# A change to a kernel

A Trainium2 kernel in raw Bass. Each change is traced through the code before it is run; then its result is given, and at the end why.

## The inputs

From the reference program:

~~~python
kernel_name = 'mk_vit_tower_d1_tok_img2048_r4_05d85d'
~~~

The reference program's inputs, by name, type and shape:

~~~text
x: float32 [32, 64, 64, 2]
L0_tok_A: float32 [64, 64, 64, 2]
L0_tok_B: float32 [64, 64, 2]
L0_tok_log_dt: float32 [64, 1]
L0_attn_wq: float32 [512, 512]
L0_attn_wk: float32 [512, 512]
L0_attn_wv: float32 [512, 512]
L0_attn_wo: float32 [512, 512]
L0_attn_fq1_w: float32 [32, 32]
L0_attn_fq1_b: float32 [32]
L0_attn_fq2_w: float32 [32, 32]
L0_attn_fq2_b: float32 [32]
L0_attn_fk1_w: float32 [32, 32]
L0_attn_fk1_b: float32 [32]
L0_attn_fk2_w: float32 [32, 32]
L0_attn_fk2_b: float32 [32]
L0_attn_norm_w: float32 [32]
L0_ffn_gate_w: float32 [512, 32]
L0_ffn_w_gate: float32 [32, 512, 192]
L0_ffn_w_up: float32 [32, 512, 192]
L0_ffn_w_down: float32 [32, 192, 512]
~~~

## The kernel

This version passes the check below. Parts that the changes do not touch are left out, as marked.

~~~python
import concourse.bass as bass
from concourse import mybir
from contextlib import ExitStack
def s4_attention_moe_tower(
    nc: bass.Bass,
    a_rows: bass.AP,
    a_cols: bass.AP,
    b_col: bass.AP,
    c_col: bass.AP,
    log_dt: bass.AP,
    wq_t: bass.AP,
    wk_t: bass.AP,
    wv_t: bass.AP,
    wo_t: bass.AP,
    feat_t: bass.AP,
    feat_b: bass.AP,
    norm_w: bass.AP,
    gate_w: bass.AP,
    w_in: bass.AP,
    w_down: bass.AP,
    out: bass.AP,
):
# ... lines 23 to 25 left out
    ALU = mybir.AluOpType
    ACT = mybir.ActivationFunctionType
    AX = mybir.AxisListType.X
    ds = bass.ds
    HEADS, NST, CH, L = 64, 64, 32, 512
    T, D = CH * HEADS, L
    KC = D // 128
    DK, NH = 32, 16
    CHUNK = HEADS
    HPC = 128 // DK
    E, TOPK = 32, 8
    CAP = 2 * (T * TOPK // E)
    SUBS, HPS = 4, 4
    HPI = SUBS * HPS
    K_TURNS = HEADS // HPI
    TPG = 4
    GT = TPG * 128
    GROUPS = T // GT
    INTER = 192
    GU = 2 * INTER
    WROW = KC * GU + D
    WSLOT = WROW + D
    WSLOTS = 4
    TPE = CAP // 128
    COLS = E * TPE
    NB = 8
    TILES = -(-(T * TOPK // 128 + E - 1) // NB) * NB
    XROW = D + E
    EPS = 1e-5
    SCALE = float(DK) ** -0.5
    ctx = ExitStack()
    with ctx:
        def sb(name, shape, dt=fp32):
            return ctx.enter_context(nc.sbuf_tensor(name, shape, dt))
        def sem(name):
            return ctx.enter_context(nc.semaphore(name))
        def sems(name, n):
            return [sem(f"{name}{i}") for i in range(n)]
        psum = [ctx.enter_context(nc.psum_tensor(f"bank{i}", [128, 512], fp32)) for i in range(8)]
        h0_dram = nc.dram_tensor("h0_dram", [CH, HEADS, KC, 128], fp32, kind="Internal").ap()
        h0_tok = h0_dram.rearrange("c h b l -> (c h) (b l)")
        x_dram = nc.dram_tensor("x_dram", [T + 128, XROW], fp32, kind="Internal").ap()
        slot_dram = nc.dram_tensor("slot_dram", [128 * COLS, 1], i32, kind="Internal").ap()
# ... lines 69 to 73 left out
        head_mean = sb("head_mean", [128, 128])
        woT = sb("woT", [128, KC, D])
        gwT = sb("gwT", [128, KC, E])
        blk = sb("blk", [128, 4, 128])
        fb = sb("fb", [128, 4])
        fbs = sb("fbs", [128, 1])
# ... lines 80 to 86 left out
        bcol = sb("bcol", [128, HEADS])
        carry = sb("carry", [128, E])
        epsc = sb("epsc", [128, 1])
        spare = sb("spare", [128, 2])
        zrow = sb("zrow", [128, XROW])
        e8 = sb("e8", [128, TPG, E], i32)
        tok = sb("tok", [128, TPG], i32)
# ... lines 94 to 111 left out
        until_i = sb("until_i", [1, E], i32)
        wts_sb = sb("wts_sb", [128, WSLOTS * WSLOT])
        idxc = [sb(f"idxc{i}", [128, 1], u32) for i in range(NB)]
        REGION = 27 * 1024 + 128
        region = sb("region", [128, REGION])
        used = [0]
        def carve(*shape):
            n = 1
            for s in shape:
                n *= s
            a = region[:, used[0]:used[0] + n]
            used[0] += n
            assert used[0] <= REGION, used[0]
            names = "abcd"[:len(shape)]
            if len(shape) == 1:
                return a
            spec = f"p ({' '.join(names)}) -> p {' '.join(names)}"
            return a.rearrange(spec, **{k: v for k, v in zip(names[1:], shape[1:])})
        RX = carve(HPI, 256)
        TY = carve(HPI, 256)
# ... lines 132 to 138 left out
        used[0] = 0
        xn = carve(TPG, D)
        xT = carve(KC, GT)
        qb = carve(KC, GT)
        kb = carve(KC, GT)
        vb = carve(TPG, D)
        at_f1 = used[0]
        f1 = carve(2, GT)
        at_sT = used[0]
        sT = carve(TPG, HPC, KC, CHUNK)
        at_sq = used[0]
        sq = carve(2, GT)
        rt = carve(2, GT)
        end_sq = used[0]
        oT = carve(2, 2, KC, 128)
        end_oT = used[0]
        used[0] = at_f1
        ob = carve(2, GT)
        used[0] = at_sT
        xT2 = carve(KC, GT)
        used[0] = at_sq
        xn2 = carve(TPG, D)
        assert used[0] == end_sq
        used[0] = end_oT
        wqT = carve(KC, D)
        wkT = carve(KC, D)
        wvT = carve(KC, D)
        bst = carve(TPG, 6)
# ... lines 167 to 188 left out
        used[0] = 0
# ... lines 190 to 214 left out
        a_own = sem("a_own")
# ... lines 216 to 218 left out
        a_sq = sem("a_sq")
        a_on = sem("a_on")
# ... lines 221 to 223 left out
        a_xst = sem("a_xst")
# ... lines 225 to 245 left out
        NKR = 7
        Y1 = KR0 + NKR
        FIN = Y1 + 3
        LEVELS = FIN + 1
        SQUARES = [lv for lv in range(Y1) if lv != PL]
        TURNED = range(Y1 - 1)
# ... lines 252 to 256 left out
        def numbered(steps):
            return {step: n + 1 for n, step in enumerate(steps)}
        M_EV = numbered([(kind, lv) for kind, lv, u in k_order if u == 0])
        R_EV = [("x", -1)]
# ... lines 261 to 263 left out
        R_EV = numbered(R_EV + [("x", FIN)])
        T_EV = []
# ... lines 266 to 268 left out
        T_EV = numbered(T_EV + [("y", Y1 + i) for i in range(3)])
        NM_EV, NR_EV, NT_EV = len(M_EV), len(R_EV), len(T_EV)
        C_W2 = 3 * HPC + 2
        T_DVE = 14
        def gathered(t, u):
            return 16 * (t // NB + 1) if isinstance(t, int) else (16 // NB) * (t - u) + 16
        def heads_of(u):
            return range(u * HPS, (u + 1) * HPS)
        def sub(u):
            return slice(u * HPS, (u + 1) * HPS)
        PAIRS = TPG // 2
        last_products = [f"P.{j}" for j in range(1, TPG)]
        experts_in = [f"T2.{k}" for k in range(KC)] + ["LG"]
        def s_units(j):
            return [f"S.{j}.{i}" for i in range(HPC)]
        def attention_units(before):
            units = [f"T1.{k}" for k in range(KC)] + ["Q.0"]
            units += last_products if before else []
            units += ["Q.1", "Q.2", "Q.3", "K.0", "K.1", "K.2"]
            units += experts_in if before else []
            units += ["K.3"]
            for m in range(KC):
                units += [f"FQ1.{m}", f"FQ2.{m}", f"FK1.{m}", f"FK2.{m}"]
            units += ["V.0", "V.1"]
            units += ["POS"] if before else []
            units += ["V.2", "V.3"]
            units += s_units(0) + s_units(1) + s_units(2) + ["O.0.0", "O.0.1"] + s_units(3)
            units += ["N.0.0", "N.0.1", "O.1.0", "O.1.1", "P.0", "N.1.0", "N.1.1"]
            return units
        class Part:
            def __init__(self, units, before, group):
                self.units, self.before, self.group = units, before, group
                self.at, self.uses = {}, [0] * 8
                for n, name in enumerate(units):
                    self.at[name] = (n % 8, self.uses[n % 8])
                    self.uses[n % 8] += 1
            def count(self, name, g):
                b, c = self.at[name]
                return b, (g - self.group) * self.uses[b] + self.before[b] + c
            def after(self, runs):
                return [x + runs * y for x, y in zip(self.before, self.uses)]
        a_first = Part(attention_units(False), [0] * 8, 0)
        a_group = Part(attention_units(True), a_first.after(1), 1)
        a_last = Part(last_products + experts_in + ["POS"], a_group.after(GROUPS - 1), GROUPS)
        @block.sync
        def _(sp):
            sp.dma_start(dtb[:, :], log_dt[0, :].partition_broadcast(128)).then_inc(c_in, 16)
            sp.dma_start(bcol[:, :], b_col).then_inc(c_in, 16)
            def load_expert(e, slot):
                at = slot * WSLOT
                src = w_in[e] if isinstance(e, int) else w_in[ds(e, 1)].rearrange("a p n -> (a p) n")
                low = w_down[e] if isinstance(e, int) else w_down[ds(e, 1)].rearrange("a p n -> (a p) n")
                sp.dma_start(wts_sb[:, at:at + WROW], src).then_inc(f_win, 16)
                sp.dma_start(wts_sb[0:64, at + WROW:at + WSLOT], low).then_inc(f_win, 16)
            def load_turn(t):
                hs = ds(t * HPI, HPI) if not isinstance(t, int) else slice(t * HPI, (t + 1) * HPI)
                sp.dma_start(st_rlo, a_rows[:, hs, :]).then_inc(k_in, 16)
                sp.dma_start(st_rhi[0:64], a_rows[64:128, hs, :]).then_inc(k_in, 16)
                sp.dma_start(st_rhi[64:128], a_rows[0:64, hs, :]).then_inc(k_in, 16)
                sp.dma_start(st_tlo, a_cols[:, hs, :]).then_inc(k_in, 16)
                sp.dma_start(st_thi[0:64], a_cols[64:128, hs, :]).then_inc(k_in, 16)
                sp.dma_start(st_thi[64:128], a_cols[0:64, hs, :]).then_inc(k_in, 16)
                sp.dma_start(st_c, c_col[:, hs, :]).then_inc(k_in, 16)
            def store_turn(t):
                for u in range(SUBS):
                    sp.wait_ge(k_r[u], t * NR_EV + NR_EV)
                hs = ds(t * HPI, HPI) if not isinstance(t, int) else slice(t * HPI, (t + 1) * HPI)
                for b in range(KC):
                    sp.dma_start(h0_dram[:, hs, b, :], k_rows[32 * b:32 * b + 32]).then_inc(k_out, 16)
# ... lines 338 to 343 left out
            for i in range(HPC):
                r = slice(DK * i, DK * (i + 1))
                sp.dma_start(blk[r, :, r], feat_t).then_inc(c_w2, 16)
                sp.dma_start(fb[r, :], feat_b).then_inc(c_w2, 16)
                sp.dma_start(nwc[r, :], norm_w).then_inc(c_w2, 16)
            sp.dma_start(woT[:, :, :], wo_t).then_inc(c_w2, 16)
# ... lines 350 to 393 left out
            def link(ins):
                own[0] += 1
                ins.then_inc(c_poolx, 1)
                pool.wait_ge(c_poolx, own[0])
# ... lines 398 to 405 left out
            def first_t(it):
                pool.wait_ge(k_in, 112 * it + 112)
                for u in range(SUBS):
                    pool.wait_ge(k_mm[u], it * NM_EV + 1)
                    def dts(x, n):
                        return x[:, ds(it * HPI + u * HPS, HPS)].unsqueeze(2).to_broadcast([128, HPS, n])
                    pool.tensor_tensor(TY[:, sub(u), 0:64], st_tlo[:, sub(u), :], dts(hdn, NST), ALU.mult)
                    pool.tensor_tensor(TY[:, sub(u), 64:128], st_thi[:, sub(u), :], dts(hd, NST), ALU.mult)
                    pool.tensor_tensor(TY[:, sub(u), 128:160], st_c[:, sub(u), :], dts(hdn, CH), ALU.mult)\
                        .then_inc(k_ti[u], 1)
# ... lines 416 to 458 left out
            def gather(t, u):
                col = pool.value_load(step_i[1:2, ds(t, 1)], min_val=0, max_val=COLS)
                pool.tensor_copy(idxc[u][:, :], slots[:, ds(col, 1)].bitcast(u32)).then_inc(f_idx, 1)
                pool.wait_ge(f_idx, 1)
                pool.sem_inc(f_idx, -1)
                pool.indirect_dma_start(
                    out=xg[u], out_offset=None, in_=x_dram,
                    in_offset=bass.IndirectOffsetOnAxis(ap=idxc[u][:, 0:1], axis=0)).then_inc(f_xg[u], 16)
            def add_rows(t, u):
                pool.wait_ge(f_ye, t + 3)
                pool.sem_inc(p_seen, 1)
                pool.indirect_dma_start(
                    out=out, out_offset=bass.IndirectOffsetOnAxis(ap=idxc[u][:, 0:1], axis=0),
                    in_=ysb[u % 2], in_offset=None, compute_op=ALU.add).then_inc(f_scat, 16)
            def added(t):
                pool.wait_ge(f_scat, 16 * t + 16)
                pool.sem_inc(f_done, 1)
            for t in range(NB - 1):
                gather(t, t)
            def step(t, u):
                add_rows(t, u)
                if not isinstance(t, int) or t + NB - 1 < TILES:
                    gather(t + NB - 1, (u + NB - 1) % NB)
                added(t)
# ... lines 483 to 488 left out
        def _(pe):
# ... lines 490 to 536 left out
            def attention(part, g):
                def bank(name):
                    b, n = part.count(name, g)
                    pe.wait_ge(a_free[b], n + 1)
                    return psum[b]
                def filled(ins, name):
                    ins.then_inc(a_full[part.at[name][0]], 1)
                def taken(name):
                    b, n = part.count(name, g)
                    pe.wait_ge(a_free[b], n + 2)
                def all_taken(names):
                    for name in {part.at[name][0]: name for name in names}.values():
                        taken(name)
                for name in part.units:
# ... lines 551 to 563 left out
                    elif kind in ("Q", "K"):
                        m = ix[0]
                        wt = wqT if kind == "Q" else wkT
                        for k in range(KC):
                            if kind == "Q" and m == 0:
                                taken(f"T1.{k}")
                            last = pe.matmul(ps[:, :], wt[:, k, m * 128:(m + 1) * 128], xT[:, k, :],
                                             start=(k == 0), stop=(k == KC - 1))
                    elif kind == "V":
                        j = ix[0]
# ... lines 574 to 576 left out
                    elif kind in ("FQ1", "FQ2", "FK1", "FK2"):
                        m = ix[0]
                        src = qb if kind[1] == "Q" else kb
                        if kind[2] == "1":
                            taken(f"{kind[1]}.{m}")
                        f = (0 if kind[1] == "Q" else 2) + int(kind[2]) - 1
                        last = pe.matmul(ps[:, :], blk[:, f, :], src[:, m, :], start=True, stop=True)
                    elif kind == "S":
                        j, i = ix
                        r = slice(DK * i, DK * i + DK)
# ... lines 587 to 593 left out
                                                 kb[r, m, c], qb[r, m, c], start=True, stop=True,
                                                 tile_position=(DK * i, q * CHUNK))
                    elif kind == "O":
                        pair, q = ix
                        rows = slice(q * CHUNK, (q + 1) * CHUNK)
                        for jj in range(2):
                            j = 2 * pair + jj
                            all_taken([f"V.{j}"] + s_units(j))
                            pe.sem_inc(pe_seen, 1)
                            for m in range(KC):
                                c = (jj * KC + m) * CHUNK
                                for i in range(HPC):
                                    h = HPC * m + i
                                    last = pe.matmul(ps[DK * i:DK * (i + 1), c:c + CHUNK],
                                                     vb[rows, j, h * DK:(h + 1) * DK], sT[rows, j, i, m, :],
                                                     start=True, stop=True, tile_position=(q * CHUNK, DK * i))
                    elif kind == "N":
                        n = 2 * ix[0] + ix[1]
                        pe.wait_ge(a_sq, 2 * PAIRS * g + n + 1)
                        last = pe.matmul(ps[:, :], head_mean[:, :], sq[:, ix[1], :], start=True, stop=True)
                    elif kind == "P":
                        j = ix[0]
                        if j == 0:
                            pe.wait_ge(a_on, 2 * PAIRS * g + 2)
                        else:
                            pe.wait_ge(a_on, 2 * PAIRS * (g - 1) + 2 * (j // 2) + 2)
                        for k in range(KC):
                            last = pe.matmul(ps[:, :], oT[:, j // 2, j % 2, k, :], woT[:, k, :],
                                             start=(k == 0), stop=(k == KC - 1))
                    elif kind == "LG":
                        for j in range(TPG):
# ... lines 625 to 642 left out
            pe.wait_ge(t_dve, 1)
            pe.matmul(psum[0][0:E, 0:128], carry[:, :], ones[:, :], start=True, stop=True).then_inc(t_pe, 1)
            pe.wait_ge(t_dve, 3)
            pe.matmul(psum[1][:, 0:2 * E], ntc[:, :], ui[:, :, :].rearrange("p a b -> p (a b)"),
                      start=True, stop=True).then_inc(t_pe, 1)
            pe.wait_ge(t_dve, 10)
            pe.transpose(psum[2][0:2, 0:128], step_t[:, 0, :], ident[:, :])
            pe.transpose(psum[2][0:2, 128:256], step_t[:, 1, :], ident[:, :]).then_inc(t_pe, 1)
            for x in (f_xtf, f_gu, f_htf, f_y):
                pe.sem_inc(x, 2)
            pe.wait_ge(t_dve, T_DVE)
            def turn_inputs(t, u):
                pe.wait_ge(f_xg[u], gathered(t, u))
                pe.wait_ge(f_xt, t + 1)
                ps = psum[u % 2]
                for k in range(KC):
                    last = pe.transpose(ps[:, k * 128:(k + 1) * 128], xg[u][:, k * 128:(k + 1) * 128], ident[:, :])
                last.then_inc(f_xtf, 1)
            def expert_of(t):
                e = pe.value_load(step_i[0:1, ds(t, 1)], min_val=0, max_val=E - 1)
                return e, weights_of(t)
            def weights_of(t):
                return pe.value_load(woff_i[0:1, ds(t, 1)], min_val=0, max_val=(WSLOTS - 1) * WSLOT)
            def gate_up(t, u, e, at):
                pe.wait_ge(f_win, 32 * e + 32)
                pe.wait_ge(f_xt, t + 3)
                pe.wait_ge(f_h, t + 1)
                ps = psum[2 + u % 2]
                for k in range(KC):
                    last = pe.matmul(ps[:, 0:GU], xgT[u % 2][:, k, :], wts_sb[:, ds(at + k * GU, GU)],
                                     start=(k == 0), stop=(k == KC - 1))
                last.then_inc(f_gu, 1)
            def turn_products(t, u):
                pe.wait_ge(f_h, t + 3)
                pe.wait_ge(f_ht, t + 1)
                ps = psum[4 + u % 2]
                pe.transpose(ps[:, 0:128], hg[u % 2][:, 0:128], ident[:, :])
                pe.transpose(ps[0:64, 128:256], hg[u % 2][:, 128:192], ident[:, :]).then_inc(f_htf, 1)
            def down(t, u, at):
                pe.wait_ge(f_ht, t + 3)
                pe.wait_ge(f_ye, t + 1)
                ps = psum[6 + u % 2]
                pe.matmul(ps[:, :], hT[u % 2][:, 0, :], wts_sb[:, ds(at + KC * GU, D)], start=True, stop=False)
                pe.matmul(ps[:, :], hT[u % 2][0:64, 1, :], wts_sb[0:64, ds(at + WROW, D)], start=False, stop=True)\
                    .then_inc(f_y, 1)
# ... lines 688 to 714 left out
        def _(act):
            act.wait_ge(c_in, 32)
            act.activation(hd[:, :], dtb[:, :], ACT.Exp).then_inc(c_exp, 1)
            with act.Fori(0, K_TURNS) as it:
                for n in range(FIN * SUBS + 2):
                    lv, u = (n - 2) // SUBS, (n - 2) % SUBS
                    if n >= 2 and lv in TURNED:
                        beta = psum[2 * u + 1][:, :].rearrange("p (q n) -> p q n", q=HPS)
                        act.wait_ge(k_mm[u], it * NM_EV + M_EV["tr", lv] + 1)
                        act.activation(TY[:, sub(u), 0:128], beta[:, :, :], ACT.Copy).then_inc(k_t[u], 1)
                    lv, u = n // SUBS, n % SUBS
                    if lv in SQUARES:
# ... lines 727 to 729 left out
                    elif Y1 <= lv < FIN:
                        beta = psum[2 * u + 1][:, :].rearrange("p (q n) -> p q n", q=HPS)
                        c = 128 + CH * (lv - Y1 + 1)
                        act.wait_ge(k_mm[u], it * NM_EV + M_EV["mm", lv] + 1)
                        act.activation(TY[:, sub(u), c:c + CH], beta[:, :, 0:CH], ACT.Copy).then_inc(k_t[u], 1)
            def root(x, var, std, n):
                act.wait_ge(var, n)
                act.activation(x, x, ACT.Sqrt, bias=epsc[:, 0:1]).then_inc(std, 1)
            def attention(part, g, has_next):
                def full(name):
                    b, n = part.count(name, g)
                    act.wait_ge(a_full[b], n + 1)
                    return psum[b]
                def taken(name):
                    b, n = part.count(name, g)
                    act.wait_ge(a_free[b], n + 2)
                def free(ins, name):
                    ins.then_inc(a_free[part.at[name][0]], 1)
                for name in part.units:
                    kind, *ix = name.split(".")
                    ix = [int(x) for x in ix]
                    if kind in ("T1", "T2"):
                        if name == "T2.0":
                            root(rstd2, a_var2, a_std2, g)
                        if kind == "T1" or ix[0] % 2 == 0:
                            dst = xT if kind == "T1" else xT2
                            free(act.activation(dst[:, ix[0], :], full(name)[:, :], ACT.Copy), name)
                    elif kind in ("Q", "K", "V"):
                        dst = {"Q": qb, "K": kb, "V": vb}[kind]
                        free(act.activation(dst[:, ix[0], :], full(name)[:, :], ACT.Copy), name)
                        if name == f"K.{KC - 1}" and has_next:
                            root(rstd, a_var, a_std, g + 2)
                    elif kind in ("FQ1", "FK1"):
                        m = ix[0]
                        if m >= 1:
                            taken(f"FQ2.{m - 1}" if kind == "FQ1" else f"FK2.{m - 1}")
                        if kind == "FQ1":
                            last = act.activation(f1[:, 0, :], full(name)[:, :], ACT.Identity, bias=fbs[:, 0:1],
                                                  scale=SCALE)
                        else:
                            last = act.activation(f1[:, 1, :], full(name)[:, :], ACT.Identity, bias=fb[:, 2:3])
                        free(last, name)
                    elif kind == "O":
                        if name == "O.0.0":
                            act.wait_ge(a_xst, 16 * g + 16)
                        if ix[0]:
                            act.wait_ge(a_on, 2 * PAIRS * g + ix[1] + 1)
                        act.activation(sq[:, ix[1], :], full(name)[:, :], ACT.Square).then_inc(a_sq, 1)
                        free(act.activation(ob[:, ix[1], :], psum[part.at[name][0]][:, :], ACT.Copy), name)
                    elif kind == "N":
                        free(act.activation(rt[:, ix[1], :], full(name)[:, :], ACT.Sqrt, bias=epsc[:, 0:1]), name)
                    elif kind == "LG":
                        taken(name)
                        act.activation(ex, lg, ACT.Exp).then_inc(a_ex, 1)
# ... lines 784 to 791 left out
            def inputs_out(t, u):
                act.wait_ge(f_xtf, t + 3)
                act.wait_ge(f_gu, t + 1)
                act.activation(xgT[u % 2], psum[u % 2][:, :].rearrange("p (a b) -> p a b", a=KC), ACT.Copy)\
                    .then_inc(f_xt, 1)
            def silu(t, u):
                act.wait_ge(f_gu, t + 3)
                act.wait_ge(f_h, t + 1)
                act.activation(sg[u % 2], psum[2 + u % 2][:, 0:INTER], ACT.Silu).then_inc(f_sg, 1)
            inputs_out(0, 0)
            with act.Fori(0, TILES // NB - 1) as it:
# ... lines 803 to 810 left out
        def _(dve):
            dve.wait_ge(c_exp, 1)
            dve.wait_ge(c_pool, 1)
            dve.tensor_scalar(hd[:, :], hd[:, :], 0.5, None, ALU.mult).then_inc(c_dve, 1)
            dve.wait_ge(c_dve, 1)
            dve.tensor_scalar(hds[:, :], hd[:, :], sgn[:, 0:1], None, ALU.mult).then_inc(c_dve, 1)
            dve.tensor_scalar(hdn[:, :], hd[:, :], sgn[:, 0:1], -1.0, ALU.mult, ALU.mult).then_inc(c_dve, 1)
            dve.wait_ge(c_dve, 3)
            OWN_K = 2 * SUBS
            with dve.Fori(0, K_TURNS) as it:
                own = [0]
                def link(ins):
                    own[0] += 1
                    ins.then_inc(k_own, 1)
                    dve.wait_ge(k_own, it * OWN_K + own[0])
# ... lines 826 to 828 left out
                    def dts(x, n):
                        return x[:, ds(it * HPI + u * HPS, HPS)].unsqueeze(2).to_broadcast([128, HPS, n])
# ... lines 831 to 838 left out
                for lv in range(LEVELS):
                    if Y1 <= lv < FIN:
                        continue
                    for u in range(SUBS):
                        alpha = psum[2 * u][:, :].rearrange("p (q n) -> p q n", q=HPS)
                        S = sub(u)
# ... lines 845 to 879 left out
            dve.wait_ge(c_w2, 16 * C_W2)
            dve.tensor_scalar(fbs[:, :], fb[:, 0:1], SCALE, None, ALU.mult).then_inc(c_dve, 1)
            for k in range(KC):
                last = dve.tensor_scalar(woT[:, k, :], woT[:, k, :], nwc[:, 0:1], None, ALU.mult)
            last.then_inc(c_dve, 1)
            dve.sem_inc(a_idd, 1)
            def bc(x, n):
                return x.unsqueeze(2).to_broadcast([128, x.shape[1], n])
            def tile_of(g, j):
                if isinstance(g, int):
                    return hid[:, g * TPG + j, :]
                return hid[:, ds(g * TPG + j, 1), :].rearrange("p a d -> p (a d)")
            def attention(part, g, has_next):
                own = [0]
                def link(ins):
                    own[0] += 1
                    ins.then_inc(a_own, 1)
                    dve.wait_ge(a_own, own[0])
                def full(name):
                    b, n = part.count(name, g)
                    dve.wait_ge(a_full[b], n + 1)
                    return psum[b]
                def taken(name):
                    b, n = part.count(name, g)
                    dve.wait_ge(a_free[b], n + 2)
                def free(ins, name):
                    ins.then_inc(a_free[part.at[name][0]], 1)
                def variances(r, var):
                    link(last_stats[0])
                    for j in range(TPG):
                        last = dve.bn_aggr(mv[:, j, :], bst[:, j, :])
                    link(last)
                    dve.tensor_copy(r, mv[:, :, 1:2].rearrange("p a b -> p (a b)")).then_inc(var, 1)
                def normalise(dst, gg, j, r):
                    return dve.tensor_scalar(dst[:, j, :], tile_of(gg, j), mv[:, j, 0:1], r[:, j:j + 1],
                                             ALU.subtract, ALU.mult)
                last_stats = [None]
                def norm_before():
                    for j in range(TPG):
                        last_stats[0] = dve.bn_stats(bst[:, j, :], tile_of(g - 1, j))
                    variances(rstd2, a_var2)
                    dve.wait_ge(a_std2, g)
                    link(dve.reciprocal(rstd2, rstd2))
                    dve.wait_ge(a_xst, 16 * g)
                    dve.memset(spare[:, 0:1], 0.0)
                    for j in range(TPG):
                        last = normalise(xn2, g - 1, j, rstd2)
                    last.then_inc(a_xn2, 1)
                if part is None:
                    dve.wait_ge(a_h, 16)
                    for j in range(TPG):
                        last_stats[0] = dve.bn_stats(bst[:, j, :], tile_of(0, j))
                    variances(rstd, a_var)
                    dve.wait_ge(a_std, 1)
                    link(dve.reciprocal(rstd, rstd))
# ... lines 935 to 940 left out
                for name in part.units:
                    kind, *ix = name.split(".")
                    ix = [int(x) for x in ix]
                    if kind == "T2":
                        if ix[0] % 2:
                            free(dve.tensor_copy(xT2[:, ix[0], :], full(name)[:, :]), name)
                    elif kind == "K" and nxt is not None:
                        if ix[0] == 0:
                            dve.wait_ge(a_h, 16 * g + 32)
                            dve.memset(spare[:, 1:2], 0.0)
                        last_stats[0] = dve.bn_stats(bst[:, ix[0], :], tile_of(nxt, ix[0]))
                        if ix[0] == KC - 1:
                            variances(rstd, a_var)
                    elif kind in ("FQ2", "FK2"):
                        m = ix[0]
                        taken(f"{kind[:2]}1.{m}")
                        dst, x, bias = (qb, 0, 1) if kind == "FQ2" else (kb, 1, 3)
                        free(dve.scalar_tensor_tensor(dst[:, m, :], full(name)[:, :], fb[:, bias:bias + 1], f1[:, x, :],
                                                      ALU.add, ALU.mult), name)
                        if name == "FQ2.0" and nxt is not None:
                            dve.wait_ge(a_std, g + 2)
                            link(dve.reciprocal(rstd, rstd))
                        if kind == "FK2" and nxt is not None:
                            last = normalise(xn, nxt, m, rstd)
                            if m == TPG - 1:
                                last.then_inc(a_xn, 1)
# ... lines 967 to 969 left out
                                               full(name)[:, 0:KC * CHUNK].rearrange("p (a b) -> p a b", a=KC),
                                               mask[:, :].unsqueeze(1).to_broadcast([128, KC, CHUNK]), ALU.mult), name)
                    elif kind == "N":
                        pair, q = ix
                        taken(f"O.{pair}.{q}")
                        taken(name)
                        link(dve.reciprocal(rt[:, q, :], rt[:, q, :]))
                        dve.tensor_tensor(
                            oT[:, pair, :, :, q * CHUNK:(q + 1) * CHUNK],
                            ob[:, q, :].rearrange("p (a b c) -> p a b c", a=2, b=KC),
                            rt[:, q, :].rearrange("p (a b c) -> p a b c", a=2, b=KC), ALU.mult).then_inc(a_on, 1)
                    elif kind == "P":
                        tile = tile_of(g - 1 if ix[0] else g, ix[0])
                        free(dve.tensor_tensor(tile, full(name)[:, :], tile, ALU.add), name)
                        if ix[0] == TPG - 1:
                            taken(name)
                            norm_before()
                    elif kind == "LG":
                        ps = full(name)[:, 0:TPG * E].rearrange("p (a b) -> p a b", b=E)
                        link(dve.tensor_reduce(mx, ps, AX, ALU.max))
# ... lines 990 to 1000 left out
                        link(last)
                        dve.tensor_scalar(sel, pr2, 0.0, None, ALU.is_lt).then_inc(a_sel, 1)
                        dve.wait_ge(a_sel, g)
                        link(dve.tensor_tensor(pm, pr, sel, ALU.mult))
# ... lines 1005 to 1035 left out
            def listed(ins):
                n[0] += 1
                ins.then_inc(t_dve, 1)
                dve.wait_ge(t_dve, n[0])
# ... lines 1040 to 1069 left out
            def results_out(t, u):
                dve.wait_ge(f_y, t + 3)
                dve.wait_ge(f_done, t + 1)
                dve.tensor_copy(ysb[u % 2], psum[6 + u % 2][:, :]).then_inc(f_ye, 1)
            def products_out(t, u):
                dve.wait_ge(f_htf, t + 3)
                dve.wait_ge(f_y, t + 1)
                dve.tensor_copy(hT[u % 2][:, 0, :], psum[4 + u % 2][:, 0:128])
                dve.tensor_copy(hT[u % 2][0:64, 1, :], psum[4 + u % 2][0:64, 128:256]).then_inc(f_ht, 1)
            def products(t, u):
                e = dve.value_load(step_i[0:1, ds(t, 1)], min_val=0, max_val=E - 1)
                dve.wait_ge(f_xg[u], gathered(t, u))
                dve.wait_ge(f_htf, t + 1)
                dve.wait_ge(f_sg, t + 3)
                dve.scalar_tensor_tensor(hg[u % 2], psum[2 + u % 2][:, INTER:GU], xg[u][:, ds(e + D, 1)],
                                         sg[u % 2], ALU.mult, ALU.mult).then_inc(f_h, 1)
            def step(t, u):
                known = isinstance(t, int)
                if not known or 0 <= t - 2:
                    results_out(t - 2, (u - 2) % NB)
                if not known or 0 <= t - 1 < TILES:
                    products_out(t - 1, (u - 1) % NB)
                if not known or t < TILES:
                    products(t, u)
# ... lines 1094 to 1100 left out
_NAMES = ["a_rows", "a_cols", "b_col", "c_col", "log_dt", "wq_t", "wk_t", "wv_t", "wo_t", "feat_t", "feat_b",
          "norm_w", "gate_w", "w_in", "w_down"]
def kernel(**inputs):
# ... lines 1104 to 1108 left out
    A, B, X = x["L0_tok_A"], x["L0_tok_B"], x["x"]
    def chunks(w):
        return w.reshape(4, 128, w.shape[1]).transpose(1, 0, 2)
# ... lines 1112 to 1132 left out
    for name in _NAMES:
        a = np.ascontiguousarray(host[name])
        arrays[f"in_{name}"] = a
        args.append(nc.dram_tensor(f"in_{name}", a.shape, mb.dt.from_np(a.dtype), kind="ExternalInput").ap())
    out = nc.dram_tensor("out_0", [2048 + 128, 512], mb.dt.from_np(np.dtype("float32")), kind="ExternalOutput").ap()
# ... lines 1138 to 1141 left out
~~~

## The check

Each version is built for the chip and then run in the instruction-level simulator with its race detector on. The run must end, and the outputs must be finite and agree with the reference within bounds. A version can fail by a data race, a semaphore race, a deadlock, NaN or inf, wrong values, a read of memory that it has not written, or a refusal by the build. The simulator fills memory that was never written with NaN and refuses most reads of bytes that still belong to an earlier tile.

## Change 1, to the kernel above

~~~diff
--- before.py
+++ after.py
@@ -38,7 +38,7 @@
     SUBS, HPS = 4, 4
     HPI = SUBS * HPS
     K_TURNS = HEADS // HPI
-    TPG = 4
+    TPG = 2
     GT = TPG * 128
     GROUPS = T // GT
     INTER = 192
@@ -87,7 +87,7 @@
         bcol = sb("bcol", [128, HEADS])
         carry = sb("carry", [128, E])
         epsc = sb("epsc", [128, 1])
-        spare = sb("spare", [128, 2])
+        spare = sb("spare", [128, 3])
         zrow = sb("zrow", [128, XROW])
         e8 = sb("e8", [128, TPG, E], i32)
         tok = sb("tok", [128, TPG], i32)
@@ -112,7 +112,7 @@
         until_i = sb("until_i", [1, E], i32)
         wts_sb = sb("wts_sb", [128, WSLOTS * WSLOT])
         idxc = [sb(f"idxc{i}", [128, 1], u32) for i in range(NB)]
-        REGION = 27 * 1024 + 128
+        REGION = 26 * 1024
         region = sb("region", [128, REGION])
         used = [0]
         def carve(*shape):
@@ -142,24 +142,14 @@
         qb = carve(KC, GT)
         kb = carve(KC, GT)
         vb = carve(TPG, D)
-        at_f1 = used[0]
         f1 = carve(2, GT)
-        at_sT = used[0]
         sT = carve(TPG, HPC, KC, CHUNK)
-        at_sq = used[0]
-        sq = carve(2, GT)
-        rt = carve(2, GT)
-        end_sq = used[0]
-        oT = carve(2, 2, KC, 128)
-        end_oT = used[0]
-        used[0] = at_f1
-        ob = carve(2, GT)
-        used[0] = at_sT
+        sq = carve(2, TPG * KC * CHUNK)
+        rt = carve(2, TPG * KC * CHUNK)
+        ob = carve(2, TPG * KC * CHUNK)
+        oT = carve(TPG, KC, 128)
+        xn2 = carve(TPG, D)
         xT2 = carve(KC, GT)
-        used[0] = at_sq
-        xn2 = carve(TPG, D)
-        assert used[0] == end_sq
-        used[0] = end_oT
         wqT = carve(KC, D)
         wkT = carve(KC, D)
         wvT = carve(KC, D)
@@ -276,24 +266,24 @@
             return range(u * HPS, (u + 1) * HPS)
         def sub(u):
             return slice(u * HPS, (u + 1) * HPS)
-        PAIRS = TPG // 2
-        last_products = [f"P.{j}" for j in range(1, TPG)]
+        norm_o = ["N.0", "N.1"]
+        products_o = [f"P.{j}" for j in range(TPG)]
         experts_in = [f"T2.{k}" for k in range(KC)] + ["LG"]
         def s_units(j):
             return [f"S.{j}.{i}" for i in range(HPC)]
         def attention_units(before):
-            units = [f"T1.{k}" for k in range(KC)] + ["Q.0"]
-            units += last_products if before else []
-            units += ["Q.1", "Q.2", "Q.3", "K.0", "K.1", "K.2"]
+            units = [f"T1.{k}" for k in range(KC)]
+            units += norm_o if before else []
+            units += ["Q.0", "Q.1", "Q.2"]
+            units += products_o if before else []
+            units += ["Q.3", "K.0", "K.1", "K.2"]
             units += experts_in if before else []
             units += ["K.3"]
             for m in range(KC):
                 units += [f"FQ1.{m}", f"FQ2.{m}", f"FK1.{m}", f"FK2.{m}"]
-            units += ["V.0", "V.1"]
+            units += ["V.0"]
             units += ["POS"] if before else []
-            units += ["V.2", "V.3"]
-            units += s_units(0) + s_units(1) + s_units(2) + ["O.0.0", "O.0.1"] + s_units(3)
-            units += ["N.0.0", "N.0.1", "O.1.0", "O.1.1", "P.0", "N.1.0", "N.1.1"]
+            units += ["V.1"] + s_units(0) + s_units(1) + ["O.0", "O.1"]
             return units
         class Part:
             def __init__(self, units, before, group):
@@ -309,7 +299,7 @@
                 return [x + runs * y for x, y in zip(self.before, self.uses)]
         a_first = Part(attention_units(False), [0] * 8, 0)
         a_group = Part(attention_units(True), a_first.after(1), 1)
-        a_last = Part(last_products + experts_in + ["POS"], a_group.after(GROUPS - 1), GROUPS)
+        a_last = Part(norm_o + products_o + experts_in + ["POS"], a_group.after(GROUPS - 1), GROUPS)
         @block.sync
         def _(sp):
             sp.dma_start(dtb[:, :], log_dt[0, :].partition_broadcast(128)).then_inc(c_in, 16)
@@ -567,7 +557,7 @@
                         for k in range(KC):
                             if kind == "Q" and m == 0:
                                 taken(f"T1.{k}")
-                            last = pe.matmul(ps[:, :], wt[:, k, m * 128:(m + 1) * 128], xT[:, k, :],
+                            last = pe.matmul(ps[:, 0:GT], wt[:, k, m * 128:(m + 1) * 128], xT[:, k, :],
                                              start=(k == 0), stop=(k == KC - 1))
                     elif kind == "V":
                         j = ix[0]
@@ -580,7 +570,7 @@
                         if kind[2] == "1":
                             taken(f"{kind[1]}.{m}")
                         f = (0 if kind[1] == "Q" else 2) + int(kind[2]) - 1
-                        last = pe.matmul(ps[:, :], blk[:, f, :], src[:, m, :], start=True, stop=True)
+                        last = pe.matmul(ps[:, 0:GT], blk[:, f, :], src[:, m, :], start=True, stop=True)
                     elif kind == "S":
                         j, i = ix
                         r = slice(DK * i, DK * i + DK)
@@ -594,31 +584,26 @@
                                                  kb[r, m, c], qb[r, m, c], start=True, stop=True,
                                                  tile_position=(DK * i, q * CHUNK))
                     elif kind == "O":
-                        pair, q = ix
+                        q = ix[0]
                         rows = slice(q * CHUNK, (q + 1) * CHUNK)
-                        for jj in range(2):
-                            j = 2 * pair + jj
+                        for j in range(TPG):
                             all_taken([f"V.{j}"] + s_units(j))
                             pe.sem_inc(pe_seen, 1)
                             for m in range(KC):
-                                c = (jj * KC + m) * CHUNK
+                                c = (j * KC + m) * CHUNK
                                 for i in range(HPC):
                                     h = HPC * m + i
                                     last = pe.matmul(ps[DK * i:DK * (i + 1), c:c + CHUNK],
                                                      vb[rows, j, h * DK:(h + 1) * DK], sT[rows, j, i, m, :],
                                                      start=True, stop=True, tile_position=(q * CHUNK, DK * i))
                     elif kind == "N":
-                        n = 2 * ix[0] + ix[1]
-                        pe.wait_ge(a_sq, 2 * PAIRS * g + n + 1)
-                        last = pe.matmul(ps[:, :], head_mean[:, :], sq[:, ix[1], :], start=True, stop=True)
+                        pe.wait_ge(a_sq, 2 * (g - 1) + ix[0] + 1)
+                        last = pe.matmul(ps[:, :], head_mean[:, :], sq[:, ix[0], :], start=True, stop=True)
                     elif kind == "P":
                         j = ix[0]
-                        if j == 0:
-                            pe.wait_ge(a_on, 2 * PAIRS * g + 2)
-                        else:
-                            pe.wait_ge(a_on, 2 * PAIRS * (g - 1) + 2 * (j // 2) + 2)
+                        pe.wait_ge(a_on, 2 * g)
                         for k in range(KC):
-                            last = pe.matmul(ps[:, :], oT[:, j // 2, j % 2, k, :], woT[:, k, :],
+                            last = pe.matmul(ps[:, :], oT[:, j, k, :], woT[:, k, :],
                                              start=(k == 0), stop=(k == KC - 1))
                     elif kind == "LG":
                         for j in range(TPG):
@@ -753,10 +738,11 @@
                             root(rstd2, a_var2, a_std2, g)
                         if kind == "T1" or ix[0] % 2 == 0:
                             dst = xT if kind == "T1" else xT2
-                            free(act.activation(dst[:, ix[0], :], full(name)[:, :], ACT.Copy), name)
+                            free(act.activation(dst[:, ix[0], :], full(name)[:, 0:GT], ACT.Copy), name)
                     elif kind in ("Q", "K", "V"):
                         dst = {"Q": qb, "K": kb, "V": vb}[kind]
-                        free(act.activation(dst[:, ix[0], :], full(name)[:, :], ACT.Copy), name)
+                        n = D if kind == "V" else GT
+                        free(act.activation(dst[:, ix[0], :], full(name)[:, 0:n], ACT.Copy), name)
                         if name == f"K.{KC - 1}" and has_next:
                             root(rstd, a_var, a_std, g + 2)
                     elif kind in ("FQ1", "FK1"):
@@ -764,20 +750,17 @@
                         if m >= 1:
                             taken(f"FQ2.{m - 1}" if kind == "FQ1" else f"FK2.{m - 1}")
                         if kind == "FQ1":
-                            last = act.activation(f1[:, 0, :], full(name)[:, :], ACT.Identity, bias=fbs[:, 0:1],
+                            last = act.activation(f1[:, 0, :], full(name)[:, 0:GT], ACT.Identity, bias=fbs[:, 0:1],
                                                   scale=SCALE)
                         else:
-                            last = act.activation(f1[:, 1, :], full(name)[:, :], ACT.Identity, bias=fb[:, 2:3])
+                            last = act.activation(f1[:, 1, :], full(name)[:, 0:GT], ACT.Identity, bias=fb[:, 2:3])
                         free(last, name)
                     elif kind == "O":
-                        if name == "O.0.0":
-                            act.wait_ge(a_xst, 16 * g + 16)
-                        if ix[0]:
-                            act.wait_ge(a_on, 2 * PAIRS * g + ix[1] + 1)
-                        act.activation(sq[:, ix[1], :], full(name)[:, :], ACT.Square).then_inc(a_sq, 1)
-                        free(act.activation(ob[:, ix[1], :], psum[part.at[name][0]][:, :], ACT.Copy), name)
+                        q = ix[0]
+                        act.activation(sq[:, q, :], full(name)[:, :], ACT.Square).then_inc(a_sq, 1)
+                        free(act.activation(ob[:, q, :], psum[part.at[name][0]][:, :], ACT.Copy), name)
                     elif kind == "N":
-                        free(act.activation(rt[:, ix[1], :], full(name)[:, :], ACT.Sqrt, bias=epsc[:, 0:1]), name)
+                        free(act.activation(rt[:, ix[0], :], full(name)[:, :], ACT.Sqrt, bias=epsc[:, 0:1]), name)
                     elif kind == "LG":
                         taken(name)
                         act.activation(ex, lg, ACT.Exp).then_inc(a_ex, 1)
@@ -943,24 +926,25 @@
                     ix = [int(x) for x in ix]
                     if kind == "T2":
                         if ix[0] % 2:
-                            free(dve.tensor_copy(xT2[:, ix[0], :], full(name)[:, :]), name)
+                            free(dve.tensor_copy(xT2[:, ix[0], :], full(name)[:, 0:GT]), name)
                     elif kind == "K" and nxt is not None:
                         if ix[0] == 0:
                             dve.wait_ge(a_h, 16 * g + 32)
                             dve.memset(spare[:, 1:2], 0.0)
-                        last_stats[0] = dve.bn_stats(bst[:, ix[0], :], tile_of(nxt, ix[0]))
+                        if ix[0] < TPG:
+                            last_stats[0] = dve.bn_stats(bst[:, ix[0], :], tile_of(nxt, ix[0]))
                         if ix[0] == KC - 1:
                             variances(rstd, a_var)
                     elif kind in ("FQ2", "FK2"):
                         m = ix[0]
                         taken(f"{kind[:2]}1.{m}")
                         dst, x, bias = (qb, 0, 1) if kind == "FQ2" else (kb, 1, 3)
-                        free(dve.scalar_tensor_tensor(dst[:, m, :], full(name)[:, :], fb[:, bias:bias + 1], f1[:, x, :],
+                        free(dve.scalar_tensor_tensor(dst[:, m, :], full(name)[:, 0:GT], fb[:, bias:bias + 1], f1[:, x, :],
                                                       ALU.add, ALU.mult), name)
                         if name == "FQ2.0" and nxt is not None:
                             dve.wait_ge(a_std, g + 2)
                             link(dve.reciprocal(rstd, rstd))
-                        if kind == "FK2" and nxt is not None:
+                        if kind == "FK2" and nxt is not None and m < TPG:
                             last = normalise(xn, nxt, m, rstd)
                             if m == TPG - 1:
                                 last.then_inc(a_xn, 1)
@@ -970,19 +954,19 @@
                                                full(name)[:, 0:KC * CHUNK].rearrange("p (a b) -> p a b", a=KC),
                                                mask[:, :].unsqueeze(1).to_broadcast([128, KC, CHUNK]), ALU.mult), name)
                     elif kind == "N":
-                        pair, q = ix
-                        taken(f"O.{pair}.{q}")
+                        q = ix[0]
                         taken(name)
                         link(dve.reciprocal(rt[:, q, :], rt[:, q, :]))
                         dve.tensor_tensor(
-                            oT[:, pair, :, :, q * CHUNK:(q + 1) * CHUNK],
-                            ob[:, q, :].rearrange("p (a b c) -> p a b c", a=2, b=KC),
-                            rt[:, q, :].rearrange("p (a b c) -> p a b c", a=2, b=KC), ALU.mult).then_inc(a_on, 1)
+                            oT[:, :, :, q * CHUNK:(q + 1) * CHUNK],
+                            ob[:, q, :].rearrange("p (a b c) -> p a b c", a=TPG, b=KC),
+                            rt[:, q, :].rearrange("p (a b c) -> p a b c", a=TPG, b=KC), ALU.mult).then_inc(a_on, 1)
                     elif kind == "P":
-                        tile = tile_of(g - 1 if ix[0] else g, ix[0])
+                        tile = tile_of(g - 1, ix[0])
                         free(dve.tensor_tensor(tile, full(name)[:, :], tile, ALU.add), name)
                         if ix[0] == TPG - 1:
                             taken(name)
+                            dve.memset(spare[:, 2:3], 0.0)
                             norm_before()
                     elif kind == "LG":
                         ps = full(name)[:, 0:TPG * E].rearrange("p (a b) -> p a b", b=E)
~~~

### Trace

1. Hunks, in order.
- `TPG` 4 to 2: `GT` 512 to 256, `GROUPS` 4 to 8.
- `spare` gains a third column.
- `REGION` becomes 26624 words.
- Carving: `f1`, `sT`, `sq`, `rt`, `ob`, `oT`, `xn2`, `xT2` become consecutive.
- Unit lists: N and P.0 move into the next group; one V now comes before POS; `a_last` starts with `norm_o`.
- PE Q/K and FQ/FK write `ps[:, 0:GT]`.
- PE O loops over both tiles; N waits `2 * (g - 1) + ix[0] + 1`; P waits `a_on` at `2 * g`.
- ACT T, Q, K and FQ1/FK1 read `0:GT`, V reads `0:D`; O loses its `a_xst` and `a_on` waits.
- DVE T2 and FQ2/FK2 read `0:GT`; K takes `bn_stats` only for `ix[0] < TPG`; normalise only for `m < TPG`.
- DVE N loses `taken(O...)`; P uses tile `g - 1` and adds a memset of `spare[:, 2:3]`.

2. Space. `xn`, `xT`, `qb`, `kb`, `vb` take 5 x 1024 = 5120 words. `f1` adds 512 and `sT` adds 2*4*4*64 = 2048, giving 7680. `sq`, `rt`, `ob`, `oT`, `xn2`, `xT2` add 6 x 1024, giving 13824. The three weights add 6144, giving 19968, and `bst` adds 12. About 6600 words remain for unprinted carves. The SSM-phase and expert-phase carves are partly left out, so their fit in 26624 cannot be formed.

3. Shapes. A Q product writes 256 fp32 columns, inside one 2 KiB bank. `sq[:, q, :]` is TPG*KC*CHUNK = 512 wide and matches a full bank. O's largest column start is (1*4+3)*64 = 448, ending at 512, so all columns are written before Square reads them. The `oT[:, :, :, q*64:...]` slice is 2x4x64, and `ob` rearranges to 2x4x64. These agree.

4. Is `sq` ready for PE N? In group g, groups 0..g-1 have given 2g increments of `a_sq`. N.0 at g=1 waits for 1, N.1 for 2; at g=8 they wait for 15 and 16. Each wait names its own half, closed by `pe.wait_ge(a_sq, 2 * (g - 1) + ix[0] + 1)`.

5. Is `ob` ready for DVE N without the removed `taken(O...)`? ACT writes `ob[q]` in the previous group, ahead of its Sqrt for N.q. The Trainium skill's PSUM page calls the ScalarE queue strict FIFO, and `taken(name)` waits for that Sqrt's completion increment. The chain also passes through the earlier O release whenever PE reuses that bank. `ob` is covered.

6. May ACT overwrite `ob` and `sq` in group g without its old `a_on` wait? PE P in group g waits `a_on >= 2 * g`, after both DVE N products. PE O follows P, and ACT O waits `full(name)`. The readers of `ob` are therefore ordered. PE N read `sq` before DVE could make those increments. The old `a_xst` wait guarded `xn2` aliasing `sq`; they are now separate, and the DVE rewrite of `xn2` keeps `dve.wait_ge(a_xst, 16 * g)`.

7. `oT` and `rt`. DVE N in group g rewrites `oT` after DVE P in group g-1 waited for the full products. ACT rewrites `rt` only after PE N of group g, which follows P's `a_on` wait in g-1. Both close.

8. Deadlock around the moved units? Loop order and banks: T1 0-3, N 4-5, Q.0-2 6,7,0, P 1-2, Q.3 3, K.0-2 4-6, T2 7,0,1,2, LG 3, K.3 4. DVE at P.1 frees its bank, then `norm_before` waits `a_std2`. ACT must reach T2.0's `root`, through Q.3 and K.0-K.2, all freed by ACT. PE can run those without DVE. No cycle appears. The new memset touches a fresh column that nobody printed reads.

9. DVE K at group 1. `if ix[0] < TPG` assigns `last_stats[0]` at K.0 and K.1 only. At K.3, `variances` runs `link(last_stats[0])`, which does `ins.then_inc(a_own, 1)` on the K.1 instruction. Is anything linked between K.1 and K.3? The list is K.0, K.1, K.2, T2.0..T2.3, LG, K.3, and LG contains `link(dve.tensor_reduce(mx, ps, AX, ALU.max))` and more. Previously K.3 issued its own `bn_stats` immediately before `variances`, so the increment and the count stayed aligned.

10. Count by hand, taking `own[0]` from zero at the group's start. N.0 and N.1 give 1 and 2; `norm_before` gives 3 (stats), 4 (aggregate), 5 (reciprocal). K.1's `bn_stats` now carries an increment, attached late, raising the semaphore to 6 when it executes. The trace count is still 5 when LG is written. LG's reduce gets count 6 and the wait `a_own >= 6`, yet that value already exists from `bn_stats`; the reduce itself raises it to 7. The wait no longer covers the reduce. If the semaphore's base differs through unseen reset lines, the shift of one remains, since the extra increment sits before every LG link.

11. Does every LG link slip? For each link with count n, increments before its instruction already equal n. One printed case: `link(last)` is followed by `dve.tensor_scalar(sel, pr2, ...)`, and `link(dve.tensor_tensor(pm, pr, sel, ALU.mult))` protects `pm` for whatever comes next. LG's softmax and top-k chain needs each result at once; its middle lines are left out, but the links exist for those reads. The Trainium skill's VectorE page states that a same-engine read after write is not made safe by the DRAIN and needs a semaphore, with stale values measured. All increments come from one engine in order, so no different increments compete; the missing order lies between data accesses.

12. The first part and the last. `a_first` has K.0..K.3 with no LG between, so its late increment lands before the next counted link and stays harmless. `a_last` has no K units. The loop body, g = 1..7, meets the shift on its first trip, in LG. At K.3 the counts realign, so the later `bn_aggr` is properly ordered and no hang follows.

13. Other places. `tile_of(g - 1, ix[0])` adds P to the previous group's tile, before `norm_before` reads it, with `taken(name)` between. FK2 normalises m = 0 and 1, and `last.then_inc(a_xn, 1)` fires at m = 1. These hold.

14. Weighing: banks, aliases and cross-engine waits close. The one fault is the increment placed on K.1's `bn_stats` while LG's links lie in between; it breaks every LG link on every schedule of group 1. Values might survive or go stale, but the detector should see unordered write and read pairs on DVE first. Forecast: a data race in the LG chain.

Verdict before the run: it fails with a data race (chance of passing: 6 in 100).

### Result

The version failed with a data race.

~~~text
RaceCondition: Single-core race (core 0)
READ(region) without proper synchronization with prior op WRITE(region) which is DVE instruction #687, but this READ is only synchronized with DVE instructions through #686.
Prior Instruction I-5662 : DVE TensorReduce wait:S[a_full3]>=R[DVE_tmp_5611] out=[dt.float32@region_set+19988:[[26624, 128], [1, 2]]] in=[dt.float32@bank3_set:[[512, 128], [32, 2], [1, 32]]] op=AluOpType.max axis=AxisListType.X  update:S[a_own]++1
Current Instruction I-5664 : DVE TensorTensor wait:S[a_own]>=6 out=[dt.float32@region_set+19990:[[26624, 128], [1, 64]]] in=[dt.float32@bank3_set:[[512, 128], [1, 64]], dt.float32@region_set+19988:[[26624, 128], [1, 2], [0, 32]]] op=AluOpType.subtract  update:S[a_free3]++1
~~~

## Trying a fix

Steps 9 to 11 found this. I-5662 is LG's `dve.tensor_reduce(mx, ps, AX, ALU.max)`, DVE #687; I-5664 reads `mx` behind `a_own` >= 6, which K.1's late-tagged `bn_stats` already supplied. The repair must issue the last `bn_stats` at K.3, beside `variances`.

~~~diff
--- before.py
+++ after.py
@@ -932,6 +932,7 @@
                             dve.wait_ge(a_h, 16 * g + 32)
                             dve.memset(spare[:, 1:2], 0.0)
-                        if ix[0] < TPG:
-                            last_stats[0] = dve.bn_stats(bst[:, ix[0], :], tile_of(nxt, ix[0]))
+                        if ix[0] >= KC - TPG:
+                            j = ix[0] - (KC - TPG)
+                            last_stats[0] = dve.bn_stats(bst[:, j, :], tile_of(nxt, j))
                         if ix[0] == KC - 1:
                             variances(rstd, a_var)
~~~

K.2 and K.3 now take tiles 0 and 1, still after the `a_h` wait at K.0. The tagged `bn_stats` stands after every LG link and directly before its own wait, so each count again covers its instruction. No shape, space or total count changes. `bst` is free by K.2, since `norm_before` has linked `bn_aggr`. The remaining risk is a fault hidden behind this early stop, in the moved units or in left-out lines about stores and POS; a pass is more likely. Chance of passing: 77 in 100.

The patched version passed the check.

The run confirms the realigned links in the simulator; the patched version was not run on a chip. The patch cures the fault, giving up early statistics: the last `bn_stats` now follows LG. "The repair must issue" it at K.3 is too strong: linking it at K.1, and no longer in the `variances` call at K.3, would also supply the order. "`norm_before` has linked `bn_aggr`" does not fit `a_first`, which has no P; `variances` under `part is None` links it there. No other late link is printed.

## Why change 1 failed

The rule comes from the message and from the Trainium skill's VectorE page: a same-engine read after write on DVE needs a wait or an explicit drain, and a counted wait covers its instruction only if every earlier increment is already in the count. Before the change K.3 issued its own `bn_stats` directly before `variances`, so no LG link stood between the tagged instruction and its count. The page measured stale [P,1] statistics from `tensor_reduce` used as the next op's per-partition scalar. Here `mx` is a broadcast tensor operand, so harm on a chip is likely, not run.

The trace in hindsight. The forecast was right. Steps 9 to 11 decided it.

Step 5: "ACT writes `ob[q]` in the previous group, ahead of its Sqrt" leans on ACT's queue order, and that is what carries group 1. The bank reuse it adds does not cover that group: `a_first` has 40 units, so its O.0 and O.1 sit in banks 6 and 7, while T1 and N of the next group take banks 0 to 5. From group 2 on, the previous group's O.0 and O.1 sit in banks 0 and 1, which PE reuses no later than N. The conclusion stands for the simulator, since the patched version keeps this code. Step 12's "g = 1..7" fits the groups that run `a_group`'s units with `GROUPS` 8, though the loop lines are left out; group 7 has no next group, so it takes no K statistics and meets no shift.

Step 2 left the other phases' space open, and step 11 rested partly on left-out LG lines. The build and the patched version settle the space, and the message shows the first LG pair. The patched version's result also supports steps 6 to 8 for the simulator.

To carry over. When a helper attaches a counted semaphore increment to a remembered earlier instruction, and a change skips later updates of that memory, check whether other counted links on the same semaphore are now issued between the instruction and the helper's call.
